# Rotary cross-attention over 64 batches followed by a routed expert layer

A Trainium2 kernel in raw Bass, and a series of changes to it. Each change is traced through the code, then its result is given.

The kernel runs cross-attention over 64 batches of 64 rows and then a shared expert and 16 routed experts, with one hand-written instruction stream for each engine. Every stream walks the same numbered steps, from -8 to 68, with steps 8 to 55 in a hardware loop; `at.has(off)` tells whether a stage has a batch to handle in a step, and `wait` drops any plain integer of 0 or less. The sync queue loads `X`, the context and weights and moves split bf16 parts through `scratch` into four rotating `Q` and `K` buffers; rows 64 and up of those buffers are padded beforehand, and `K` carries -1.0 in rows 96 and 97 so that the matmul subtracts what `Mt` puts in the same rows of `Q`. TensorE multiplies into PSUM banks, the scalar engine takes exponentials and evacuates banks, the vector engine keeps statistics and maxima, and gpsimd zeroes buffers, splits values and scatters rows to expert slots. Counting semaphores alone order the engines and the DMAs.

## The inputs

The reference program's inputs, by name, type and shape:

~~~text
x: float32 [64, 64, 256]
ctx_2048: float32 [64, 64, 256]
L0_xattn_Wq: float32 [64, 64]
L0_xattn_bq: float32 [64]
L0_xattn_Wk: float32 [64, 64]
L0_xattn_bk: float32 [64]
L0_xattn_Wv: float32 [64, 64]
L0_xattn_bv: float32 [64]
L0_xattn_Wo: float32 [64, 64]
L0_xattn_bo: float32 [64]
L0_ffn_Wr: float32 [16, 256]
L0_ffn_bias: float32 [16]
L0_ffn_Wg: float32 [16, 256, 128]
L0_ffn_Wu: float32 [16, 256, 128]
L0_ffn_Wd: float32 [16, 128, 256]
L0_ffn_sWg: float32 [256, 128]
L0_ffn_sWu: float32 [256, 128]
L0_ffn_sWd: float32 [128, 256]
~~~

## The kernel

This version passes the check below. Parts that the changes do not touch are left out, as marked.

~~~python
from contextlib import ExitStack
import concourse.bass as bass
from concourse import mybir
ALU = mybir.AluOpType
ACT = mybir.ActivationFunctionType
AX = mybir.AxisListType
F32 = mybir.dt.float32
BF16 = mybir.dt.bfloat16
I32 = mybir.dt.int32
class Step:
    def __init__(self, r, i=None, turn=4):
        self.r, self.i, self.turn = r, i, turn
    def batch(self, off=0):
        return self.r + off if self.i is None else self.turn * self.i + (self.r + off)
    def pair(self, off=0):
        h = (self.r + off) // 2
        return h if self.i is None else self.turn // 2 * self.i + h
    def mod(self, n, off=0):
        return (self.r + off) % n
    def odd_pair(self, off=0):
        return (self.r + off) // 2 % 2
    def value(self, per_batch, add):
        v = per_batch * self.r + add
        return v if self.i is None else (self.turn * per_batch) * self.i + v
    def pairs(self, off, per=1, add=0):
        v = per * ((self.r + off) // 2) + add
        return v if self.i is None else (self.turn // 2 * per) * self.i + v
    def turns(self, off, n, per, add=0):
        v = per * ((self.r + off) // n) + add
        return v if self.i is None else (self.turn // n * per) * self.i + v
    def has(self, off, n=64):
        return self.i is not None or 0 <= self.r + off < n
def wait(eng, sem, value, most=None):
    if isinstance(value, int):
        if most is not None:
            value = min(value, most)
        if value <= 0:
            return
    eng.wait_ge(sem, value)
def xattn_moe(nc, x, ctx_in, w6, bias6, rope, ident_in, w_router, b_router, w_gu, w_down, shared_gu, shared_down, counts, below, out):
    NB, C, T = 64, 64, 256
    P = 128
    H, D = 8, 8
    NP = NB // 2
    PARTS = 3
    KR = PARTS * PARTS * D
    MROW = 96
    SCALE = float(D) ** -0.5
    EPS = 1e-5
    E, I = 16, 128
    TT = NP
    NS = 80
    ROW = T + 4
    BIG = 1024.0
    slots = nc.dram_tensor("slots", (NS * P, ROW), F32, kind="Internal").ap()
    results = nc.dram_tensor("results", (2 * TT * P, T), F32, kind="Internal").ap()
    SLOTS = PARTS + 2 * PARTS - 1
    scratch = nc.dram_tensor("parts", (NB, SLOTS, C, T), BF16, kind="Internal").ap()
    with ExitStack() as stack:
        def sb(name, shape, dt=F32):
            return stack.enter_context(nc.sbuf_tensor(name, shape, dt))
        def psum(name):
            return stack.enter_context(nc.psum_tensor(name, [P, 512], F32))
        def sem(name):
            return stack.enter_context(nc.semaphore(name))
        X = sb("X", [P, NP, T])
# ... lines 67 to 75 left out
        st1 = sb("st1", [P, 2, 6])
        mv1 = sb("mv1", [P, NP, 2])
        std1 = sb("std1", [P, NP])
        rstd1 = sb("rstd1", [P, NP])
        shift1 = sb("shift1", [P, NP])
        xn = sb("xn", [P, 2, T])
        work = sb("work", [P, 4, 2, T])
# ... lines 83 to 85 left out
        QK = sb("QK", [P, 8, H, T], BF16)
        Q = [QK[:, i] for i in range(4)]
        K = [QK[:, 4 + i] for i in range(4)]
        M = sb("M", [P, 2, 2 * H])
# ... lines 90 to 92 left out
        V = [wide[:, 1024 * i:1024 * i + 1024].rearrange("p (s b h e) -> p s b h e", s=2, b=2, h=H) for i in range(2)]
        Pr = [sb(f"Pr{i}", [P, 2 * T]) for i in range(H)]
        O = sb("O", [P, 2 * T])
        rden = sb("rden", [P, 16])
        On = [sb(f"On{i}", [P, 2, P]) for i in range(2)]
        OT = sb("OT", [P, T])
# ... lines 99 to 116 left out
        LG = sb("LG", [P, TT * E])
# ... lines 118 to 138 left out
        bank_b = psum("bank_b")
        tile_bank = (bank_a, bank_b)
        before_bank, all_bank = bank_a, bank_b
        up_bank, mid_bank, down_bank = bank_st, (bank_o, bank_s[2]), bank_s[0:2]
        taken = [((n - 11) % 16 % 3, 1)[(n - 11) % 16 == 15] for n in range(2 * H)]
        S_BANK = (taken[:H], taken[H:])
        S_BACK = [[next(d for d in range(1, 9) if taken[H * m + k - d] == taken[H * m + k]) for k in range(H)]
                  for m in range(2)]
        s_x = [sem(f"s_xin{g}") for g in range(8)]
        s_w = sem("s_w")
        s_zero = sem("s_zero")
        s_pad = sem("s_pad")
        s_wd = sem("s_wd")
        s_ck = [sem(f"s_ck{i}") for i in range(2)]
        s_cv = [sem(f"s_cv{i}") for i in range(2)]
        s_ptw = [sem(f"s_ptw{i}") for i in range(4)]
        s_stk = [sem(f"s_stk{i}") for i in range(4)]
        s_mr = [sem(f"s_mr{i}") for i in range(2)]
        s_st1 = sem("s_st1")
        s_mv1 = sem("s_mv1")
        s_std1 = sem("s_std1")
        s_rstd1 = sem("s_rstd1")
        s_rc1 = sem("s_rc1")
        s_xn = sem("s_xn")
        s_proj = sem("s_proj")
# ... lines 164 to 197 left out
        s_wr = sem("s_wr")
        s_blank = sem("s_blank")
        s_fill = sem("s_fill")
        s_id = sem("s_id")
# ... lines 202 to 232 left out
        FIRST, LAST = -8, 69
        LOOP = (8, 56)
        def steps(eng, step, first=FIRST, loop=LOOP, last=LAST, turn=4):
            for b in range(first, loop[0]):
                step(Step(b, None, turn))
            with eng.Fori(loop[0] // turn, loop[1] // turn) as i:
                for r in range(turn):
                    step(Step(r, i, turn))
            for b in range(loop[1], last):
                step(Step(b, None, turn))
        def implied(eng, at, sem_, value):
            if at.i is None:
                wait(eng, sem_, value)
        MINUS = -1.0058441162109375
        def padding(i):
            q, k = Q[i].bitcast(F32), K[i].bitcast(F32)
            return [(q[64:P], 0.0), (k[64:MROW], 0.0), (k[MROW:P], MINUS)]
        def apart(eng):
            eng.wait_ge(s_w, 48)
        block = stack.enter_context(nc.Block())
        @block.sync
        def _(sp):
            for g in range(2):
                sp.dma_start(X[:, 4 * g:4 * g + 4, :],
                             x.rearrange("(n p) t -> p n t", p=P)[:, 4 * g:4 * g + 4, :]).then_inc(s_x[g], 16)
            sp.dma_start(bias[:], bias6).then_inc(s_w, 16)
            sp.dma_start(tab[:], rope).then_inc(s_w, 16)
            sp.dma_start(ident[:], ident_in).then_inc(s_w, 16)
            sp.wait_ge(s_zero, 1)
            sp.dma_start(w[0:C, :, 0:C], w6).then_inc(s_wd, 16)
            sp.dma_start(w[C:P, :, C:P], w6).then_inc(s_wd, 16)
            for g in range(2, 8):
                sp.dma_start(X[:, 4 * g:4 * g + 4, :],
                             x.rearrange("(n p) t -> p n t", p=P)[:, 4 * g:4 * g + 4, :]).then_inc(s_x[g], 16)
            def alone(sem_, value):
                wait(sp, sem_, known(value))
            def known(index):
                if not isinstance(index, int):
                    sp.compute_val(index)
                return index
            def load(dst, sems, at, off, pair):
                p = at.odd_pair(off)
                sp.dma_start(dst[:, p:p + 1, :].rearrange("p a t -> p (a t)"),
                             ctx_in.rearrange("(n p) t -> n p t", p=P)[bass.ds(pair, 1), :, :]
                             .rearrange("n p t -> (n p) t")).then_inc(sems[p], 16)
            def weights(n):
                e = 4 * n
                if n == 0:
                    sp.dma_start(wr[:], w_router.rearrange("(c p) i -> p c i", p=P)).then_inc(s_wr, 16)
                    sp.dma_start(br[:], b_router).then_inc(s_wr, 16)
                for c in range(2):
                    sp.dma_start(wgu[:, e:e + 4, c, :],
                                 w_gu.rearrange("e (c p) i -> p e c i", p=P)[:, e:e + 4, c, :]).then_inc(s_wx, 16)
                sp.dma_start(wd[:, e:e + 4, :], w_down[e:e + 4].rearrange("e p t -> p e t")).then_inc(s_wx, 16)
            def late_weights():
                for n in range(4):
                    sp.wait_ge(s_ptw[n], (32, 64)[n % 2] * NP // 2)
                sp.dma_start(sgu, shared_gu.rearrange("(c p) i -> p c i", p=P)).then_inc(s_wx, 16)
                for dst, src in ((sd, shared_down), (cnt, counts), (low, below)):
                    sp.dma_start(dst, src).then_inc(s_wx, 16)
            def fill(n):
                alone(s_blank, 2)
                sp.dma_start(slots.rearrange("(n p) t -> p n t", p=P)[:, 10 * n:10 * n + 10, :],
                             blank.rearrange("p (o t) -> p o t", o=1).to_broadcast([P, 10, ROW])).then_inc(s_fill, 16)
            def step(at):
                if at.i is None and 0 <= at.r < 4:
                    weights(at.r)
                if at.i is None and 56 <= at.r < 64:
                    fill(at.r - 56)
                if at.i is None and at.r == 62:
                    late_weights()
                if at.r % 2 == 0 and at.has(8):
                    pair = known(at.pair(8))
                    alone(s_proj, at.value(1, 6))
                    load(ctx_k, s_ck, at, 8, pair)
                if at.r % 2 == 0 and at.has(4):
                    pair = known(at.pair(4))
                    alone(s_vp, at.pairs(4, add=-1))
                    load(ctx_v, s_cv, at, 4, pair)
                if at.i is None and at.r == -3:
                    sp.wait_ge(s_pad, 3)
                    sp.wait_ge(s_zero, 16)
                if at.has(3):
                    batch = known(at.batch(3))
                    c = at.mod(4, 3)
                    q_written, k_written = known(at.turns(3, 4, 32, 32)), known(at.turns(3, 4, 64, 64))
                    used = known(at.value(8, 0))
                    alone(s_ptw[2 * at.odd_pair(3)], q_written)
                    alone(s_ptw[2 * at.odd_pair(3) + 1], k_written)
                    alone(s_ST, used)
                    src = scratch[bass.ds(batch, 1)].rearrange("a s c t -> (a s) (c t)")
                    for dst, slot, turn in ((Q[c], 0, 0), (K[c], PARTS, C * T)):
                        g = src[slot:slot + 1]
                        rows = [[turn, PARTS], [H * T, PARTS * D], [1, H * T]]
                        sp.dma_start(dst[0:KR].rearrange("r h t -> r (h t)"),
                                     bass.AP(tensor=g.tensor, offset=g.offset, ap=rows)).then_inc(s_stk[c], 16)
                if at.has(1):
                    alone(s_tme, at.value(1, 2))
                    c = at.mod(4, 1)
                    m = at.mod(2, 1)
                    sp.dma_start(Q[c][MROW:MROW + 2].rearrange("r h t -> r (h t)"), Mt[:, m, :]).then_inc(s_mr[m], 16)
                if at.has(5):
                    pair = known(at.pair(5))
                    alone(s_pt, at.value(1, 6))
                    n, qk_ = at.mod(4, 5), at.mod(2, 5)
                    dst = scratch.rearrange("(n b) s c t -> n b c s t", b=2)
                    for half in range(2):
                        to = dst[bass.ds(pair, 1), half:half + 1].rearrange("n b c s t -> (n b c) s t")
                        own = parts[C * half:C * half + C, at.odd_pair(5), qk_]
                        sp.dma_start(to[:, PARTS * qk_:PARTS * qk_ + PARTS], own).then_inc(s_ptw[n], 16)
                        if qk_:
                            sp.dma_start(to[:, 2 * PARTS:SLOTS], own[:, 0:PARTS - 1, :]).then_inc(s_ptw[n], 16)
            steps(sp, step)
            def feed(at):
                if at.has(0, NS):
                    tile, read, sent = known(at.batch()), known(at.value(1, TT - 7)), known(at.turns(-8, 4, 16, 16))
                    if at.i is not None or at.r >= 8:
                        alone(s_t, read)
                    alone(s_put[at.mod(4)], sent)
                    sp.dma_start(xg[:, at.mod(8), :],
                                 slots.rearrange("(n p) t -> n p t", p=P)[bass.ds(tile, 1)]
                                 .rearrange("n p t -> (n p) t")).then_inc(s_xg[at.mod(8)], 16)
# ... lines 355 to 369 left out
                    made = known(at.value(1, 0))
                    alone(s_comb, made)
                    sp.dma_start(out.rearrange("(g n p) t -> p g n t", n=4, p=P)[:, bass.ds(g, 1)].rearrange("p g n t -> p (g n) t"),
                                 X[:, bass.ds(4 * g, 4), :]).then_inc(s_o[m], 16)
            steps(sp, gather, 0, (2, 8), 9, 2)
            for i in range(2):
                sp.wait_ge(s_o[i], 16 * 4)
        @block.gpsimd
        def _(pool):
            pieces = [(w[:], 0.0)]
            for i in range(2):
                pieces += [(V[i][:, :, :, :, 0:8], 0.0), (V[i][:, :, :, :, 9:32], 0.0), (V[i][:, :, :, :, 8:9], 1.0)]
            for i in range(1, 4):
                pieces += padding(i)
            for n, (piece, fill) in enumerate(pieces):
                wait(pool, s_zero, n)
                nc.gpsimd.memset(piece, fill).then_inc(s_zero, 1)
            pool.wait_ge(s_zero, len(pieces))
            nc.gpsimd.memset(blank, 0.0).then_inc(s_blank, 1)
            pool.wait_ge(s_blank, 1)
            nc.gpsimd.iota(blank[:, T:T + 1].bitcast(mybir.dt.int32), pattern=[[0, 1]], base=2 * TT * P,
                           channel_multiplier=1).then_inc(s_blank, 1)
            pool.wait_ge(s_blank, 2)
            def step(at):
                if at.r % 2 == 0 and at.has(-4):
                    p = at.odd_pair(-4)
                    half, y, t = vv[:, p, 1:2], vv[:, p, 3:4], newton[:, 0:1]
                    wait(pool, s_guess, at.pairs(-4, add=1))
                    n = 0
                    for _ in range(3):
                        for dst, a, b, op in ((t, y, y, ALU.mult), (t, t, half, ALU.mult),
                                              (t, newton[:, 1:2], t, ALU.subtract), (y, y, t, ALU.mult)):
                            wait(pool, s_nw, at.pairs(-4, 14, n))
                            nc.gpsimd.tensor_tensor(dst, a, b, op).then_inc(s_nw, 1)
                            n += 1
                    wait(pool, s_nw, at.pairs(-4, 14, n))
                    nc.gpsimd.tensor_tensor(t, mv2[:, p, 0:1], y, ALU.mult).then_inc(s_nw, 1)
                    wait(pool, s_nw, at.pairs(-4, 14, n + 1))
                    nc.gpsimd.tensor_tensor(vv[:, p, 0:1], newton[:, 2:3], t, ALU.subtract).then_inc(s_nw, 1)
                if at.has(6):
                    p, h = at.odd_pair(6), at.mod(2)
                    wait(pool, s_rope, at.value(1, 7))
                    wait(pool, s_pt, at.value(1, 5))
                    nc.gpsimd.tensor_tensor(qk[:, h], rc[:, h], rs[:, h], ALU.add).then_inc(s_qk, 1)
                    wait(pool, s_ptw[at.mod(4, 6)], at.turns(6, 4, 64 if h else 32))
                    nc.gpsimd.tensor_tensor(parts[:, p, h, 0, :], rc[:, h], rs[:, h], ALU.add).then_inc(s_p1, 1)
                    wait(pool, s_p1, at.value(1, 7))
                    nc.gpsimd.tensor_tensor(rest[:, h], qk[:, h], parts[:, p, h, 0, :], ALU.subtract).then_inc(s_r1, 1)
                    nc.gpsimd.tensor_tensor(parts[:, p, h, 1, :], qk[:, h], parts[:, p, h, 0, :],
                                            ALU.subtract).then_inc(s_p2, 1)
                    wait(pool, s_p2, at.value(1, 7))
                    nc.gpsimd.tensor_tensor(parts[:, p, h, 2, :], rest[:, h], parts[:, p, h, 1, :],
                                            ALU.subtract).then_inc(s_pt, 1)
            steps(pool, step)
            ids = rows[:, :, T:T + 1].bitcast(mybir.dt.int32)
            nc.gpsimd.iota(ids, pattern=[[P, TT], [0, 1]], base=0, channel_multiplier=1).then_inc(s_id, 1)
            nc.gpsimd.memset(rows[:, :, T + 1:ROW], 0.0).then_inc(s_id, 1)
            pool.wait_ge(s_slot, 1)
            pool.wait_ge(s_id, 2)
            pool.wait_ge(s_fill, 16 * 8)
            def scatter(k, half, done):
                for n in range(TT // 2 * half, TT // 2 * (half + 1)):
                    pool.indirect_dma_start(
                        out=slots, out_offset=bass.IndirectOffsetOnAxis(ap=slot[:, k, n:n + 1], axis=0),
                        in_=rows[:, n, :], in_offset=None).then_inc(done, 16)
            for half in range(2):
                scatter(0, half, s_first[half])
            for half in range(2):
                pool.wait_ge(s_first[half], 16 * TT // 2)
                nc.gpsimd.iota(ids[:, TT // 2 * half:TT // 2 * (half + 1)], pattern=[[P, TT // 2], [0, 1]],
                               base=TT * P + TT // 2 * P * half, channel_multiplier=1).then_inc(s_id, 1)
                pool.wait_ge(s_id, 3 + half)
                scatter(1, half, s_second)
            def put(at):
                if at.has(-4, NS):
                    if at.i is not None:
                        pool.compute_val(at.value(1, TT - 3))
                    apart(pool)
                    wait(pool, s_ye, at.value(1, TT - 3))
                    pool.indirect_dma_start(
                        out=results, out_offset=bass.IndirectOffsetOnAxis(
                            ap=xg[:, at.mod(8, -4), T:T + 1].bitcast(mybir.dt.int32), axis=0),
                        in_=ys[:, at.mod(4), :], in_offset=None,
                        bounds_check=2 * TT * P - 1, oob_is_err=False).then_inc(s_put[at.mod(4)], 16)
            steps(pool, put, 0, (8, 80), NS + 4, 8)
        @block.scalar
        def _(act):
            act.wait_ge(s_mv1, 4)
            nc.scalar.activation(std1[:, 0:4], mv1[:, 0:4, 1], ACT.Sqrt, bias=eps[:, 0:1]).then_inc(s_std1, 1)
            def step(at):
                if at.i is None and at.r == -2:
                    act.wait_ge(s_mv1, NP)
                    nc.scalar.activation(std1[:, 4:NP], mv1[:, 4:NP, 1], ACT.Sqrt, bias=eps[:, 0:1]).then_inc(s_std1, 1)
                for k in range(H):
                    if at.has(0):
                        wait(act, s_ST, at.value(8, k + 1))
                        if k % 4 == 0:
                            wait(act, s_PV, at.value(2, -1 + k // 4))
                        nc.scalar.activation(Pr[k][:], bank_st[k % 2][:], ACT.Exp, scale=SCALE).then_inc(s_exp, 1)
                    if k == 1 and at.r % 2 == 0 and at.has(6):
                        p, pair = at.odd_pair(6), at.pair(6)
                        act.wait_ge(s_rstd1, 1 if at.i is None and pair < 4 else 2)
                        wait(act, s_proj, at.value(1, 3))
                        apart(act)
                        nc.scalar.activation(xn[:, p, :], X[:, bass.ds(pair, 1), :].rearrange("p a t -> p (a t)"),
                                             ACT.Identity, scale=rstd1[:, bass.ds(pair, 1)],
                                             bias=shift1[:, bass.ds(pair, 1)]).then_inc(s_xn, 1)
                    if k == 6 and at.r % 2 == 0 and at.has(-4):
                        p = at.odd_pair(-4)
                        wait(act, s_nw, at.pairs(-4, 14, 14))
                        wait(act, s_xt, at.pairs(-4))
                        wait(act, s_xcp, at.pairs(-4))
                        apart(act)
                        nc.scalar.activation(xs[:], X[:, bass.ds(at.pair(-4), 1), :].rearrange("p a t -> p (a t)"),
                                             ACT.Identity, scale=vv[:, p, 3:4], bias=vv[:, p, 0:1]).then_inc(s_xs, 1)
                    if k == 2 and at.has(1):
                        m = at.mod(2, 1)
                        wait(act, s_TM, at.value(1, 2))
                        wait(act, s_mr[m], at.turns(1, 2, 16))
                        nc.scalar.activation(Mt[:, m, :], bank_a[:].bitcast(BF16)[0:4 * H, 0:P], ACT.Copy).then_inc(s_tme, 1)
                    if k == 2 and at.has(-1):
                        wait(act, s_PV, at.value(2, 0))
                        wait(act, s_T1, at.value(1, -1))
                        nc.scalar.activation(O[:], bank_o[:], ACT.Copy).then_inc(s_Oe, 1)
                    if k == 0 and at.r % 2 == 1 and at.has(1):
                        wait(act, s_vp, at.pairs(1, add=1))
                        wait(act, s_PV, at.pairs(1, 4, -4))
                        nc.scalar.activation(
                            V[at.odd_pair(1)][:].rearrange("p s b h e -> p (s b h) e")[:, :, 0:D],
                            bank_a[:].rearrange("p (g e) -> p g e", e=D)[:, 0:32, :], ACT.Copy).then_inc(s_Ve, 1)
                    if k == 7 and at.r % 2 == 0 and at.has(-2):
                        wait(act, s_BT, at.pairs(-2, add=1))
                        wait(act, s_WO, at.pairs(-2))
                        nc.scalar.activation(OT[:], bank_b[:, 0:T], ACT.Copy).then_inc(s_BTe, 1)
                    if k == 3 and at.r % 2 == 1 and at.has(-5):
                        wait(act, s_xs, at.pairs(-5, add=1))
                        apart(act)
                        nc.scalar.activation(rows[:, bass.ds(at.pair(-5), 1), 0:T].rearrange("p a t -> p (a t)"),
                                             xs[:], ACT.Copy).then_inc(s_xcp, 1)
                    if k == 0 and at.r % 2 == 0 and at.has(-6):
                        wait(act, s_xt, at.pairs(-6, add=1))
                        wait(act, s_lg, at.pairs(-6))
                        nc.scalar.activation(xTs[0][:], bank_b[:, 0:2 * P].rearrange("p (c n) -> p c n", c=2),
                                             ACT.Copy).then_inc(s_xte, 1)
            steps(act, step)
            act.wait_ge(s_ex, 1)
            nc.scalar.activation(PC[:], PB[:], ACT.Exp).then_inc(s_ex, 1)
            nc.scalar.activation(prob[:, 0, :], prob[:, 1, :], ACT.Exp).then_inc(s_ex, 1)
            def tile(at, n, base):
                if at.has(0, n):
                    implied(act, at, s_g, at.value(1, base - 1))
                    wait(act, s_t, at.value(1, base + 1))
                    nc.scalar.activation(xTs[at.mod(2)][:], tile_bank[at.mod(2)][:, 0:2 * P]
                                         .rearrange("p (c n) -> p c n", c=2), ACT.Copy).then_inc(s_te, 1)
                if at.has(-3, n):
                    implied(act, at, s_d, at.value(1, base - 4))
                    wait(act, s_h, at.value(1, base - 2))
                    nc.scalar.activation(aT[at.mod(2, -3)][:, 0:P], mid_bank[at.mod(2, -3)][:, 0:P],
                                         ACT.Copy).then_inc(s_he, 1)
                if at.has(-1, n):
                    implied(act, at, s_a, at.value(1, base - 2))
# ... lines 531 to 533 left out
            def shared(at):
                tile(at, TT, 0)
                if at.has(1, TT):
                    wait(act, s_t, at.value(1, 0))
                    apart(act)
                    nc.scalar.activation(xn[:, at.mod(2, 1), :], rows[:, bass.ds(at.batch(1), 1), 0:T]
                                         .rearrange("p a t -> p (a t)"), ACT.Copy).then_inc(s_in, 1)
            act.wait_ge(s_xcp, NP)
            act.wait_ge(s_fill, 16 * 8)
            steps(act, shared, -1, (6, 30), TT + 3, 2)
            steps(act, lambda at: tile(at, NS, TT), 0, (8, 80), NS + 3, 8)
        @block.vector
        def _(dve):
            nc.vector.memset(eps[:], EPS)
            nc.vector.memset(newton[:, 1:2], 1.5)
            nc.vector.memset(newton[:, 2:3], 0.0)
            for piece, fill in padding(0):
                nc.vector.memset(piece, fill).then_inc(s_pad, 1)
            def stats(first, end):
                for p in range(first, end + 1):
                    if p < end:
                        if p % 4 == 0 or p == first:
                            dve.wait_ge(s_x[p // 4], 16)
                        wait(dve, s_mv1, p - 1)
                        nc.vector.bn_stats(st1[:, p % 2, :], X[:, p, :]).then_inc(s_st1, 1)
                    if p > first:
                        dve.wait_ge(s_st1, p)
                        nc.vector.bn_aggr(mv1[:, p - 1, :], st1[:, (p - 1) % 2, :]).then_inc(s_mv1, 1)
            def scales(first, end):
                dve.wait_ge(s_std1, 1 if first == 0 else 2)
                nc.vector.reciprocal(rstd1[:, first:end], std1[:, first:end]).then_inc(s_rc1, 1)
                dve.wait_ge(s_rc1, 1 if first == 0 else 2)
                nc.vector.scalar_tensor_tensor(shift1[:, first:end], mv1[:, first:end, 0], -1.0,
                                               rstd1[:, first:end], ALU.mult, ALU.mult).then_inc(s_rstd1, 1)
            stats(0, 4)
            dve.wait_ge(s_w, 48)
            nc.vector.tensor_copy(ident_b[:], ident[:]).then_inc(s_bo, 1)
            scales(0, 4)
            dve.wait_ge(s_bo, 2)
            nc.vector.tensor_tensor(beff[:], bank_a[:, 0:1], bias[:, 4:5], ALU.add).then_inc(s_beff, 1)
            rest_of_pairs = {-6: (4, 11), -5: (11, 18), -4: (18, 25), -3: (25, NP)}
            def step(at):
                for k in range(H):
                    if at.r % 2 == 1 and at.has(-3) and k == 3:
                        wait(dve, s_x2, at.pairs(-3, add=1))
                    if at.r % 2 == 1 and at.has(-3) and k == 4:
                        wait(dve, s_st2, at.pairs(-3, add=1))
                    if at.has(2):
                        c = at.mod(2)
                        wait(dve, s_S, at.value(8, 16 + k + 1))
                        if k == 0:
                            wait(dve, s_msp, at.value(1, 1))
                        nc.vector.tensor_reduce(M[:, c, 2 * k:2 * k + 2],
# ... lines 587 to 637 left out
                    if k == 5 and at.has(-1):
# ... lines 639 to 646 left out
                        nc.vector.tensor_tensor(
# ... lines 648 to 650 left out
                            ALU.mult).then_inc(s_On, 1)
                if at.i is None and at.r in rest_of_pairs:
                    stats(*rest_of_pairs[at.r])
                if at.i is None and at.r == 0:
                    scales(4, NP)
            steps(dve, step)
            done = [0]
            def then(ins):
                done[0] += 1
                ins.then_inc(s_rt, 1)
                dve.wait_ge(s_rt, done[0])
            def by_expert(t):
                return t[:].rearrange("p (n e) -> p n e", e=E)
            def over_experts(v):
                return v.rearrange("p (n o) -> p n o", o=1).to_broadcast([P, TT, E])
            def over_tiles(v):
                return v.rearrange("p (o e) -> p o e", o=1).to_broadcast([P, TT, E])
            dve.wait_ge(s_wx, 16 * 16)
            dve.wait_ge(s_lge, TT)
# ... lines 670 to 723 left out
            def product(at, n, base):
                if at.has(-1, n):
                    implied(dve, at, s_h, at.value(1, base - 2))
                    wait(dve, s_si, at.value(1, base))
                    nc.vector.tensor_tensor(ar[at.mod(2, -1)][:], sg[:, at.mod(2, -1), 0:I],
                                            up_bank[at.mod(2, -1)][:, I:2 * I], ALU.mult).then_inc(s_a, 1)
            def shared(at):
                product(at, TT, 0)
                if at.has(-4, TT):
                    wait(dve, s_d, at.value(1, -3))
                    apart(dve)
                    xp = X[:, bass.ds(at.batch(-4), 1), :].rearrange("p a t -> p (a t)")
                    nc.vector.tensor_tensor(xp, xp, down_bank[at.mod(2, -4)][:, 0:T], ALU.add).then_inc(s_ye, 1)
            steps(dve, shared, 0, (6, 32), TT + 4, 2)
            def slot_products(at):
                product(at, NS, TT)
                if at.has(-4, NS):
                    wait(dve, s_d, at.value(1, TT - 3))
                    wait(dve, s_put[at.mod(4)], at.turns(-4, 4, 16))
                    nc.vector.tensor_copy(ys[:, at.mod(4), :], down_bank[at.mod(2)][:, 0:T]).then_inc(s_ye, 1)
# ... lines 744 to 762 left out
        def _(pe):
# ... lines 764 to 767 left out
            def held(at, bank, main):
                for sem_, value, most in ((main,) if at.i is not None else (main, *readers(at, bank))):
                    wait(pe, sem_, value, most)
            def readers(at, bank):
                even = at.r % 2 == 0
                if bank is bank_a:
                    return ((s_tme, at.value(1, 1), NB), (s_On, at.value(1, -1), NB),
                            (s_Ve, at.pairs(0 if even else 1, add=1), NP))
                last, norm = (-4, -8) if even else (-3, -7)
                return ((s_rope, at.value(1, 6), NB), (s_BTe, at.pairs(last, add=1), NP),
                        (s_x2, at.pairs(-4 if even else -5, add=1), NP),
                        (s_xte, at.pairs(norm if even else -7, add=1), NP), (s_lge, at.pairs(norm, add=1), NP))
            def values(at, group, chunk):
                off = -group
# ... lines 782 to 795 left out
            def step(at):
                even = at.r % 2 == 0
                for k in range(H):
# ... lines 799 to 809 left out
                    if k == 4 and at.has(6):
                        p = at.odd_pair(6)
                        if even:
                            wait(pe, s_xn, at.pairs(6, add=1))
                            held(at, bank_b, (s_lge, at.pairs(-6, add=1), NP))
                        else:
                            wait(pe, s_ck[p], at.turns(5, 4, 16, 16))
                            held(at, bank_b, (s_x2, at.pairs(-3, add=1), NP))
                        source = xn if even else ctx_k
                        for r in range(2):
# ... lines 820 to 822 left out
                    if at.has(0):
# ... lines 824 to 829 left out
                        for s in range(2):
                            last = nc.tensor.matmul(bank_st[k % 2][:, T * s:T * s + T],
                                                    K[c][0:MROW + 2, k, P * s:P * s + P],
                                                    Q[c][0:MROW + 2, k, :], start=True, stop=True)
                        last.then_inc(s_ST, 1)
                    if not even and k == 1 and at.has(-3):
                        held(at, bank_b, (s_BTe, at.pairs(-3, add=1), NP))
                        nc.tensor.matmul(bank_b[:, 0:T], w[:, 5, :], OT[:], start=True, stop=True).then_inc(s_WO, 1)
                    if k == 2 and at.has(1):
                        wait(pe, s_msp, at.value(1, 2))
                        held(at, bank_a, (s_On, at.value(1, -1), NB) if even else (s_Ve, at.pairs(1, add=1), NP))
                        nc.tensor.transpose(bank_a[:].bitcast(BF16)[0:4 * H, 0:P],
                                            Mb[:, at.mod(2, 1)].rearrange("p a h -> p (a h)"),
# ... lines 843 to 845 left out
                    if even and k == 1 and at.has(-6):
                        if at.i is None and at.r == 6:
                            pe.wait_ge(s_wr, 32)
                        held(at, bank_b, (s_xte, at.pairs(-6, add=1), NP))
                        for c in range(2):
                            last = nc.tensor.matmul(bank_b[:, 0:E], xTs[0][:, c, :], wr[:, c, :],
# ... lines 852 to 882 left out
                    if not even and k == 7 and at.has(-5):
                        wait(pe, s_xs, at.pairs(-5, add=1))
                        held(at, bank_b, (s_rope, at.value(1, 7), NB))
                        if at.i is None:
                            wait(pe, s_x2, at.pairs(-3, add=1), NP)
                        for c in range(2):
                            last = nc.tensor.transpose(bank_b[:, P * c:P * c + P], xs[:, P * c:P * c + P], ident[:])
                        last.then_inc(s_xt, 1)
            pe.wait_ge(s_bo, 2)
            pe.wait_ge(s_zero, 7)
            steps(pe, step)
            pe.wait_ge(s_lge, NP)
            pe.wait_ge(s_x2, NP)
            pe.wait_ge(s_On, NB)
            pe.wait_ge(s_BTe, NP)
            pe.wait_ge(s_red, H * NB)
            pe.wait_ge(s_exp, H * NB)
# ... lines 900 to 934 left out
            def row_copy(at):
                wait(pe, s_in, at.value(1, 1))
                return xn[:, at.mod(2), :]
            steps(pe, lambda at: tile(at, TT, 0, row_copy, lambda at: lambda c: sgu[:, c, :], lambda at: sd[:]),
                  0, (6, 32), TT + 4, 2)
            pe.wait_ge(s_owner, 1)
            expert = {}
            def slot_rows(at):
                wait(pe, s_xg[at.mod(8)], at.turns(0, 8, 16, 16))
                return xg[:, at.mod(8), :]
            def slot_gate_up(at):
                e = expert_of(at, -1)
                if at.i is None:
                    apart(pe)
                return lambda c: wgu[:, bass.ds(e, 1), c, :].rearrange("p a i -> p (a i)")
            def slot_down(at):
                key = (at.i is None, at.r - 4)
                e = expert[key] if key in expert else expert_of(at, -4)
                if at.i is None:
                    apart(pe)
                return wd[:, bass.ds(e, 1), :].rearrange("p a t -> p (a t)")
            def expert_of(at, off):
                e = nc.values_load(owner[0:1, bass.ds(at.batch(off), 1)], engines=[mybir.EngineType.PE],
                                   min_val=0, max_val=E - 1,
                                   skip_runtime_bounds_check_because="a count of experts, at most E - 1 by its minimum")
                expert[(at.i is None, at.r + off)] = e
                return e
            steps(pe, lambda at: tile(at, NS, TT, slot_rows, slot_gate_up, slot_down), 0, (8, 80), NS + 4, 8)
def kernel(**inputs):
# ... lines 964 to 966 left out
    H, D, T = 8, 8, 256
    x = np.ascontiguousarray(np.asarray(inputs["x"]).reshape(4096, T))
    ctx = np.ascontiguousarray(np.asarray(inputs["ctx_2048"]).reshape(4096, T))
    def by_channel(a, turn=0):
        v = np.asarray(a).reshape(H, D, *np.asarray(a).shape[1:])
        return np.roll(v, -turn, axis=1).swapaxes(0, 1).reshape(np.asarray(a).shape)
# ... lines 973 to 978 left out
    ang = np.arange(T, dtype=np.float32)[None, :] * np.tile(freq, 2)[:, None]
    sign = np.where(np.arange(D) < D // 2, -1.0, 1.0).astype(np.float32)[:, None]
    one = np.stack([np.cos(ang), np.sin(ang) * sign], axis=1).astype(np.float32)
    rope = np.tile(np.repeat(one, H, axis=0), (2, 1, 1))
    arrays = {"x_dram": x, "ctx_dram": ctx, "w6": np.ascontiguousarray(w6),
              "bias6": np.ascontiguousarray(np.tile(b6, (2, 1))), "rope": np.ascontiguousarray(rope),
              "ident_dram": np.eye(128, dtype=np.float32)}
    m = {n: np.asarray(inputs["L0_ffn_" + n]) for n in ("Wr", "bias", "Wg", "Wu", "Wd", "sWg", "sWu", "sWd")}
    E, P = 16, 128
# ... lines 988 to 990 left out
    arrays |= {
        "w_router": np.ascontiguousarray(m["Wr"].T), "b_router": np.tile(m["bias"][None], (P, 1)),
        "w_gu": np.concatenate([m["Wg"], m["Wu"]], axis=2), "w_down": np.ascontiguousarray(m["Wd"]),
        "s_gu": np.concatenate([m["sWg"], m["sWu"]], axis=1), "s_down": np.ascontiguousarray(m["sWd"]),
        "counts": np.tile(counts, (P, 1)), "below": below,
    }
    nc = bacc.Bacc("TRN2", target_bir_lowering=False, num_devices=1)
    args = [nc.dram_tensor(n, a.shape, mybir.dt.from_np(a.dtype), kind="ExternalInput").ap() for n, a in arrays.items()]
    out = nc.dram_tensor("out", (4096, T), F32, kind="ExternalOutput").ap()
# ... lines 1000 to 1003 left out
~~~

## The check

Each version is built for the chip and then run in the instruction-level simulator with its race detector on. The run must end, and the outputs must be finite and agree with the reference within bounds. A version can fail by a data race (a PSUM bank conflict among them), a semaphore race, a deadlock, NaN or inf, wrong values, a read of memory that it has not written, or a refusal by the build. The simulator fills memory that was never written with NaN and refuses most reads of bytes that still belong to an earlier tile.

## Change 1, to the kernel above

This one passes the check and is taken as given; a later change starts from it.

~~~diff
--- before.py
+++ after.py
@@ -243,10 +243,6 @@
         def implied(eng, at, sem_, value):
             if at.i is None:
                 wait(eng, sem_, value)
-        MINUS = -1.0058441162109375
-        def padding(i):
-            q, k = Q[i].bitcast(F32), K[i].bitcast(F32)
-            return [(q[64:P], 0.0), (k[64:MROW], 0.0), (k[MROW:P], MINUS)]
         def apart(eng):
             eng.wait_ge(s_w, 48)
         block = stack.enter_context(nc.Block())
@@ -310,8 +306,7 @@
                     alone(s_vp, at.pairs(4, add=-1))
                     load(ctx_v, s_cv, at, 4, pair)
                 if at.i is None and at.r == -3:
-                    sp.wait_ge(s_pad, 3)
-                    sp.wait_ge(s_zero, 16)
+                    sp.wait_ge(s_pad, 12)
                 if at.has(3):
                     batch = known(at.batch(3))
                     c = at.mod(4, 3)
@@ -379,12 +374,9 @@
             pieces = [(w[:], 0.0)]
             for i in range(2):
                 pieces += [(V[i][:, :, :, :, 0:8], 0.0), (V[i][:, :, :, :, 9:32], 0.0), (V[i][:, :, :, :, 8:9], 1.0)]
-            for i in range(1, 4):
-                pieces += padding(i)
             for n, (piece, fill) in enumerate(pieces):
                 wait(pool, s_zero, n)
                 nc.gpsimd.memset(piece, fill).then_inc(s_zero, 1)
-            pool.wait_ge(s_zero, len(pieces))
             nc.gpsimd.memset(blank, 0.0).then_inc(s_blank, 1)
             pool.wait_ge(s_blank, 1)
             nc.gpsimd.iota(blank[:, T:T + 1].bitcast(mybir.dt.int32), pattern=[[0, 1]], base=2 * TT * P,
@@ -457,7 +449,7 @@
             act.wait_ge(s_mv1, 4)
             nc.scalar.activation(std1[:, 0:4], mv1[:, 0:4, 1], ACT.Sqrt, bias=eps[:, 0:1]).then_inc(s_std1, 1)
             def step(at):
-                if at.i is None and at.r == -2:
+                if at.i is None and at.r == 0:
                     act.wait_ge(s_mv1, NP)
                     nc.scalar.activation(std1[:, 4:NP], mv1[:, 4:NP, 1], ACT.Sqrt, bias=eps[:, 0:1]).then_inc(s_std1, 1)
                 for k in range(H):
@@ -547,8 +539,9 @@
             nc.vector.memset(eps[:], EPS)
             nc.vector.memset(newton[:, 1:2], 1.5)
             nc.vector.memset(newton[:, 2:3], 0.0)
-            for piece, fill in padding(0):
-                nc.vector.memset(piece, fill).then_inc(s_pad, 1)
+            for i in range(4):
+                for piece, fill in ((Q[i][64:P], 0.0), (K[i][64:MROW], 0.0), (K[i][MROW:P], -1.0)):
+                    nc.vector.memset(piece, fill).then_inc(s_pad, 1)
             def stats(first, end):
                 for p in range(first, end + 1):
                     if p < end:
@@ -571,7 +564,7 @@
             scales(0, 4)
             dve.wait_ge(s_bo, 2)
             nc.vector.tensor_tensor(beff[:], bank_a[:, 0:1], bias[:, 4:5], ALU.add).then_inc(s_beff, 1)
-            rest_of_pairs = {-6: (4, 11), -5: (11, 18), -4: (18, 25), -3: (25, NP)}
+            rest_of_pairs = {-6: (4, 8), -5: (8, 13), -4: (13, 18), -3: (18, 23), -2: (23, 28), -1: (28, NP)}
             def step(at):
                 for k in range(H):
                     if at.r % 2 == 1 and at.has(-3) and k == 3:
~~~

## Change 2, on top of change 1

~~~diff
--- before.py
+++ after.py
@@ -381,7 +381,6 @@
             pool.wait_ge(s_blank, 1)
             nc.gpsimd.iota(blank[:, T:T + 1].bitcast(mybir.dt.int32), pattern=[[0, 1]], base=2 * TT * P,
                            channel_multiplier=1).then_inc(s_blank, 1)
-            pool.wait_ge(s_blank, 2)
             def step(at):
                 if at.r % 2 == 0 and at.has(-4):
                     p = at.odd_pair(-4)
~~~

The change removes the gpsimd queue's `s_blank` wait for 2 that follows the iota into `blank`. Two things are to be checked: whether every reader of `blank`, `fill` above all, waits by itself for the iota to complete, and whether no later gpsimd instruction touches the bytes of `blank` before an ordering wait.

The memset of `blank` raises `s_blank` to 1, `pool.wait_ge(s_blank, 1)` follows, and the iota into `blank[:, T:T + 1]` raises it to 2. No other printed line increments it, so 2 means that both have completed. The DMAs that read `blank` are in `fill`, issued by the sync queue in steps 56 to 63, and each call begins with `alone(s_blank, 2)`. The scatters into `slots` come after `pool.wait_ge(s_fill, 16 * 8)`, eight fills of 16, which stand behind the same 2. Every reader waits for itself.

After the iota the gpsimd steps write `qk`, `parts`, `rest`, `vv` and `newton[:, 0:1]`, and then the ids in `rows`; none of these lines names `blank`. The first of them, the add into `qk` at step -6, waits for `s_rope` at 1.

Gpsimd cores are not held together between instructions, so partition coverage matters too. The iota and `qk[:, h]` both start at partition 0 and cover all 128, so each core meets its own sixteen partitions again, in its own order.

Verdict: it passes the check.

Result: the version passed the check.

## Change 3, to the kernel above

~~~diff
--- before.py
+++ after.py
@@ -252,18 +252,16 @@
         block = stack.enter_context(nc.Block())
         @block.sync
         def _(sp):
-            for g in range(2):
+            def load_x(g):
                 sp.dma_start(X[:, 4 * g:4 * g + 4, :],
                              x.rearrange("(n p) t -> p n t", p=P)[:, 4 * g:4 * g + 4, :]).then_inc(s_x[g], 16)
+            load_x(0)
             sp.dma_start(bias[:], bias6).then_inc(s_w, 16)
             sp.dma_start(tab[:], rope).then_inc(s_w, 16)
             sp.dma_start(ident[:], ident_in).then_inc(s_w, 16)
             sp.wait_ge(s_zero, 1)
             sp.dma_start(w[0:C, :, 0:C], w6).then_inc(s_wd, 16)
             sp.dma_start(w[C:P, :, C:P], w6).then_inc(s_wd, 16)
-            for g in range(2, 8):
-                sp.dma_start(X[:, 4 * g:4 * g + 4, :],
-                             x.rearrange("(n p) t -> p n t", p=P)[:, 4 * g:4 * g + 4, :]).then_inc(s_x[g], 16)
             def alone(sem_, value):
                 wait(sp, sem_, known(value))
             def known(index):
@@ -295,6 +293,9 @@
                 sp.dma_start(slots.rearrange("(n p) t -> p n t", p=P)[:, 10 * n:10 * n + 10, :],
                              blank.rearrange("p (o t) -> p o t", o=1).to_broadcast([P, 10, ROW])).then_inc(s_fill, 16)
             def step(at):
+                if at.i is None and at.r == -7:
+                    for g in range(1, 8):
+                        load_x(g)
                 if at.i is None and 0 <= at.r < 4:
                     weights(at.r)
                 if at.i is None and 56 <= at.r < 64:
@@ -389,7 +390,6 @@
             pool.wait_ge(s_blank, 1)
             nc.gpsimd.iota(blank[:, T:T + 1].bitcast(mybir.dt.int32), pattern=[[0, 1]], base=2 * TT * P,
                            channel_multiplier=1).then_inc(s_blank, 1)
-            pool.wait_ge(s_blank, 2)
             def step(at):
                 if at.r % 2 == 0 and at.has(-4):
                     p = at.odd_pair(-4)
~~~

The change loads group 0 of `X` at the start and groups 1 to 7 at step -7, and drops the gpsimd wait for `s_blank` at 2. Two things are to be checked: whether the sync queue reaches step -7 without needing anything that waits on `s_x[1]` to `s_x[7]`, and whether the iota into `blank` is ordered before every access to those bytes.

Before step -7 the sync queue issues `load_x(0)`, three `s_w` loads, two `w` loads and one context load, and its one effective wait is `s_zero` at 1, which the first gpsimd memset satisfies without waiting for anyone. At step -8 `alone(s_proj, at.value(1, 6))` has -2 and is dropped; at step -7 neither even-step load applies. So groups 1 to 7 go out with no need of the vector engine. Until then `stats(0, 4)` asks only for `s_x[0]`; `s_x[1]` is first asked for by `stats(4, 11)`, after vector step -6. The old loop over groups 2 to 7 is gone, so each `s_x[g]` gets 16 from a single DMA.

The iota still follows `pool.wait_ge(s_blank, 1)`, so the memset of the same bytes is complete. `fill` reads `blank` in sync steps 56 to 63 behind `alone(s_blank, 2)`, which counts the iota. The gpsimd steps write `qk`, `parts`, `rest`, `vv` and `newton`, never `blank`; the next one, into `qk`, covers all 128 partitions as the iota does, so each core keeps to the same partitions in order.

Verdict: it passes the check.

Result: the version passed the check.

## Change 4, on top of change 3

~~~diff
--- before.py
+++ after.py
@@ -385,11 +385,11 @@
             for n, (piece, fill) in enumerate(pieces):
                 wait(pool, s_zero, n)
                 nc.gpsimd.memset(piece, fill).then_inc(s_zero, 1)
-            pool.wait_ge(s_zero, len(pieces))
             nc.gpsimd.memset(blank, 0.0).then_inc(s_blank, 1)
             pool.wait_ge(s_blank, 1)
             nc.gpsimd.iota(blank[:, T:T + 1].bitcast(mybir.dt.int32), pattern=[[0, 1]], base=2 * TT * P,
                            channel_multiplier=1).then_inc(s_blank, 1)
+            pool.wait_ge(s_blank, 2)
             def step(at):
                 if at.r % 2 == 0 and at.has(-4):
                     p = at.odd_pair(-4)
~~~

The change removes the gpsimd wait for `s_zero` at `len(pieces)` before the memset of `blank` and restores the wait for `s_blank` at 2 after the iota. Two things are to be checked: whether the memset of `blank` needs no ordering against the last memset in `pieces`, and whether each consumer of the zeroed or padded buffers waits on `s_zero` far enough by itself.

`pieces` has 16 entries: one for `w`, six for `V` and nine from `padding`. Entry n waits for `s_zero` at n, so the last one is issued with 15 memsets complete and nothing in the queue now waits for its own completion before the memset of `blank`. That last entry is `k[MROW:P]` of `K[3]`, partitions 96 to 127. The next instruction is the memset of `blank`, which has no wait and covers all 128 partitions.

The two write different bytes, but the Trainium skill's GPSIMD page says that consecutive Pool instructions are no barrier between the eight cores. For a memset, cores take groups of sixteen partitions counted from its first one. The memset of `K[3]` starts at 96, so core 0 writes partitions 96 to 111; for `blank`, core 6 writes those partitions. Core 6 has no share in the first instruction and can start at once, so two cores can write the same partitions at the same time.

The consumers are covered: the sync queue waits for `s_zero` at 16 at step -3, TensorE for 7, and `fill` for `s_blank` at 2. The unordered pair of gpsimd memsets remains, a data race.

Verdict: it fails with a data race.

Result: the version failed with a data race.

~~~text
RaceCondition: Serialization hazard (Pool instruction with Q7 core 0 writing SBUF partitions 96-111 then Pool instruction with Q7 core 6 writing SBUF partitions 96-111): the earlier instruction is Pool instruction #20 and engine Pool is only synchronized with Pool instructions through #19 when the current instruction issues; two Q7 cores both reading, or both writing, the same 16 SBUF partitions at the same time can corrupt data and hang the Pool engine (seen on trn2 hardware). Make the Pool engine wait for the earlier instruction's completion before it issues the current one.
Earlier instruction:
I-749 :  PL Memset wait:S[s_zero]>=15 out=[dt.float32@QK_set+793600:[[8192, 32], [1, 1024]]] mode=Const constant=3212885888  update:S[s_zero]++1
Current instruction:
[cut]
~~~

## Change 5, on top of change 3

This one passes the check and is taken as given; later changes start from it.

~~~diff
--- before.py
+++ after.py
@@ -390,6 +390,7 @@
             pool.wait_ge(s_blank, 1)
             nc.gpsimd.iota(blank[:, T:T + 1].bitcast(mybir.dt.int32), pattern=[[0, 1]], base=2 * TT * P,
                            channel_multiplier=1).then_inc(s_blank, 1)
+            pool.wait_ge(s_blank, 2)
             def step(at):
                 if at.r % 2 == 0 and at.has(-4):
                     p = at.odd_pair(-4)
~~~

## Change 6, on top of change 5

~~~diff
--- before.py
+++ after.py
@@ -548,8 +548,9 @@
             nc.vector.memset(eps[:], EPS)
             nc.vector.memset(newton[:, 1:2], 1.5)
             nc.vector.memset(newton[:, 2:3], 0.0)
-            for piece, fill in padding(0):
-                nc.vector.memset(piece, fill).then_inc(s_pad, 1)
+            for i in range(4):
+                for piece, fill in ((Q[i][64:P], 0.0), (K[i][64:MROW], 0.0), (K[i][MROW:P], -1.0)):
+                    nc.vector.memset(piece, fill).then_inc(s_pad, 1)
             def stats(first, end):
                 for p in range(first, end + 1):
                     if p < end:
@@ -572,7 +573,7 @@
             scales(0, 4)
             dve.wait_ge(s_bo, 2)
             nc.vector.tensor_tensor(beff[:], bank_a[:, 0:1], bias[:, 4:5], ALU.add).then_inc(s_beff, 1)
-            rest_of_pairs = {-6: (4, 11), -5: (11, 18), -4: (18, 25), -3: (25, NP)}
+            rest_of_pairs = {-6: (4, 8), -5: (8, 13), -4: (13, 18), -3: (18, 23), -2: (23, 28), -1: (28, NP)}
             def step(at):
                 for k in range(H):
                     if at.r % 2 == 1 and at.has(-3) and k == 3:
~~~

The change has the vector engine memset the padding of all four `Q` and `K` buffers in bf16 and spreads the later `stats` calls over steps -6 to -1. Two things are to be checked: whether all writers of the padding are ordered against each other and the loads that follow, and whether `s_mv1` can reach `NP` while the scalar engine waits at step -2.

The vector engine now writes the padding of all four buffers, twelve memsets that count on `s_pad`. The version it starts from still has `for i in range(1, 4):` with `pieces += padding(i)`, so gpsimd also writes rows 64 and up of `Q[1]` to `Q[3]` and `K[1]` to `K[3]`, counting on `s_zero`. The first shared rows are `Q[1][64:P]`: the vector engine's fourth padding memset, and the eighth gpsimd piece, which waits only for `s_zero` at 7. Gpsimd never waits for `s_pad`, and the vector engine waits for nothing before these memsets, so two engines write the same bytes of `QK` unordered. Both put 0 or 0xBF80 halves there, so the bytes written are equal, but the detector refuses two unordered writes whatever their values. The sync queue's `s_pad` at 3 also counts only buffer 0.

A second risk is in `rest_of_pairs`: `stats(28, NP)` now ends vector step -1, while the scalar engine demands `s_mv1` at 32 before its step -2, with the `xn` that TensorE's step -2 needs behind that wait. The memsets precede every step, so the data race is met first.

Verdict: it fails with a data race.

Result: the version failed with a data race.

~~~text
RaceCondition: Single-core race (core 0)
WRITE(QK) without proper synchronization with prior op WRITE(QK) which is DVE instruction #7, but this WRITE is only synchronized with DVE instructions through #0.
Prior Instruction I-2794 : DVE Memset out=[dt.uint32@QK_set+525312:[[8192, 64], [1, 1024]]] mode=Const constant=0  update:S[s_pad]++1
Current Instruction I-733 :  PL Memset wait:S[s_zero]>=7 out=[dt.float32@QK_set+525312:[[8192, 64], [1, 1024]]] mode=Const constant=0  update:S[s_zero]++1
~~~
